# Attention loop: division of probability transposes between DMA and TensorE, and the timing of the value product

A Trainium2 kernel in Tile, reviewed for correctness before it was run.

## The reference

~~~python
import numpy as np
import jax
import jax.numpy as jnp
def _softmax(x, axis=-1):
    return jax.nn.softmax(x, axis=axis)
def _gelu(x):
    return jax.nn.gelu(x, approximate=True)
def _silu(x):
    return jax.nn.silu(x)
def _sigmoid(x):
    return jax.nn.sigmoid(x)
def _layernorm(x, axis=-1, eps=1e-05):
    m = jnp.mean(x, axis=axis, keepdims=True)
    v = jnp.var(x, axis=axis, keepdims=True)
    return (x - m) / jnp.sqrt(v + eps)
def _scatter_add(tgt, idx, src, axis=0):
    return tgt.at[idx].add(src)
def _segment_sum(src, seg, n):
    return jax.ops.segment_sum(src, seg, n)
kernel_name = 'mk_decoder_postln_d1_seqx_r4_c090d8'
def setup_inputs(seed: int=0):
    np.random.seed(seed)
    _w = jnp.asarray
    def _rec_inputs():
        import jax
        import jax.numpy as jnp
        _rk = jax.random.key(seed)
        x = -4.161e-06 + 1 * jax.random.normal(jax.random.fold_in(_rk, 1), (4, 512, 512), jnp.float32)
        _lenS = 512 - jax.random.randint(jax.random.fold_in(_rk, 7), (4,), 0, max(1, 512 // 4) + 1, jnp.int32)
        _lenS2 = 64 - jax.random.randint(jax.random.fold_in(_rk, 8), (4,), 0, max(1, 64 // 4) + 1, jnp.int32)
        _ctx_2048P = jax.random.normal(jax.random.fold_in(_rk, 11), (4, 16, 512), jnp.float32)
        _ctx_2048c = jax.random.dirichlet(jax.random.fold_in(_rk, 511), 0.3 * jnp.ones((16,), jnp.float32), (4, 64))
        _ctx_2048t = jnp.einsum('bsk,bkd->bsd', _ctx_2048c, _ctx_2048P)
        _ctx_2048t = _ctx_2048t * jax.lax.rsqrt(jnp.mean(jnp.square(_ctx_2048t)) + 1e-12) * 0.953939
        ctx_2048 = -0.000192764 + 0.999654 * (_ctx_2048t + 0.3 * jax.random.normal(jax.random.fold_in(_rk, 611), (4, 64, 512), jnp.float32))
        return (x, ctx_2048)
    x, ctx_2048 = _rec_inputs()
    def _L0_attn_setup():
        import jax, jax.numpy as jnp
        import numpy as np
        EMBED_DIM = 512
        NUM_HEADS = 32
        HEAD_DIM = EMBED_DIM // NUM_HEADS
        BATCH = 2
        SEQ_LEN = 512
        key = jax.random.key(seed)
        ks = jax.random.split(key, 5)
        scale = 1.0 / np.sqrt(EMBED_DIM)
        x = jax.random.normal(ks[0], (BATCH, SEQ_LEN, EMBED_DIM), dtype=jnp.float32)
        Wq = jax.random.normal(ks[1], (EMBED_DIM, EMBED_DIM), dtype=jnp.float32) * scale
        Wk = jax.random.normal(ks[2], (EMBED_DIM, EMBED_DIM), dtype=jnp.float32) * scale
        Wv = jax.random.normal(ks[3], (EMBED_DIM, EMBED_DIM), dtype=jnp.float32) * scale
        Wo = jax.random.normal(ks[4], (EMBED_DIM, EMBED_DIM), dtype=jnp.float32) * scale
        return {'x': x, 'Wq': Wq, 'Wk': Wk, 'Wv': Wv, 'Wo': Wo}
    _L0_attn_all = _L0_attn_setup()
    _L0_attn_in = {k: v for k, v in _L0_attn_all.items() if k in ('Wq', 'Wk', 'Wv', 'Wo')}
    del _L0_attn_all
    def _L0_xattn_setup():
        import jax, jax.numpy as jnp
        import numpy as np
        FP8_MAX = 448.0
        EPS = 1e-05
        def _fp8_roundtrip(x):
            return x.astype(jnp.float8_e4m3fn).astype(jnp.float32)
        def _div_clamp_fp8(x, scale):
            y = jnp.clip(x.astype(jnp.float32) / scale, -FP8_MAX, FP8_MAX)
            y = y.astype(jnp.bfloat16).astype(jnp.float32)
            return _fp8_roundtrip(y)
        def _ln(x, w, b):
            mu = jnp.mean(x, axis=-1, keepdims=True)
            var = jnp.mean(jnp.square(x - mu), axis=-1, keepdims=True)
            return (x - mu) * jax.lax.rsqrt(var + EPS) * w + b
        def _fp8_linear_pertensor(x, wq, w_scale, in_scale):
            xq = _div_clamp_fp8(x, in_scale)
            return jnp.einsum('bsi,oi->bso', xq * in_scale, wq) * w_scale
        def _gqa(q, k, v):
            scale = 1.0 / np.sqrt(q.shape[-1])
            scores = jnp.einsum('bsghd,btgd->bghst', q, k) * scale
            p = jax.nn.softmax(scores, axis=-1)
            return jnp.einsum('bghst,btgd->bsghd', p, v)
        key = jax.random.key(seed)
        ks = jax.random.split(key, 8)
        B, S, SC, H, NH, G, D = (2, 512, 128, 512, 16, 8, 128)
        def qw(k, out_f, in_f):
            w = jax.random.normal(k, (out_f, in_f), jnp.float32) * 0.02
            sc = jnp.max(jnp.abs(w)) / FP8_MAX
            return (_fp8_roundtrip(w / sc), sc.astype(jnp.float32))
        wq, wq_s = qw(ks[0], NH * D, H)
        wqx, wqx_s = qw(ks[1], NH * D, H)
        wk, wk_s = qw(ks[2], G * D, H)
        wv, wv_s = qw(ks[3], G * D, H)
        wproj, wp_s = qw(ks[4], H, 2 * NH * D)
        return {'hidden_states': jax.random.normal(ks[5], (B, S, H), jnp.float32), 'cond': jax.random.normal(ks[6], (B, SC, H), jnp.float32), 'ln_w': jnp.ones((H,), jnp.float32), 'ln_b': jnp.zeros((H,), jnp.float32), 'wq': wq, 'wq_scale': wq_s, 'q_in_scale': jnp.full((H,), 0.05, jnp.float32), 'wqx': wqx, 'wqx_scale': wqx_s, 'qx_in_scale': jnp.full((H,), 0.05, jnp.float32), 'wk': wk, 'wk_scale': wk_s, 'k_in_scale': jnp.full((H,), 0.05, jnp.float32), 'wv': wv, 'wv_scale': wv_s, 'v_in_scale': jnp.full((H,), 0.05, jnp.float32), 'w_kv_x': jax.random.normal(ks[7], (2 * G * D, H), jnp.float32) * 0.02, 'qln_w': jnp.ones((D,), jnp.float32), 'qln_b': jnp.zeros((D,), jnp.float32), 'kln_w': jnp.ones((D,), jnp.float32), 'kln_b': jnp.zeros((D,), jnp.float32), 'qxln_w': jnp.ones((D,), jnp.float32), 'qxln_b': jnp.zeros((D,), jnp.float32), 'kxln_w': jnp.ones((D,), jnp.float32), 'kxln_b': jnp.zeros((D,), jnp.float32), 'wproj': wproj, 'proj_w_scale': wp_s, 'proj_in_scale': jnp.asarray(0.05, jnp.float32), 'proj_smooth': jnp.full((2 * NH * D,), 0.05, jnp.float32)}
    _L0_xattn_all = _L0_xattn_setup()
    _L0_xattn_in = {k: v for k, v in _L0_xattn_all.items() if k in ('ln_w', 'ln_b', 'wq', 'wq_scale', 'q_in_scale', 'wqx', 'wqx_scale', 'qx_in_scale', 'wk', 'wk_scale', 'k_in_scale', 'wv', 'wv_scale', 'v_in_scale', 'w_kv_x', 'qln_w', 'qln_b', 'kln_w', 'kln_b', 'qxln_w', 'qxln_b', 'kxln_w', 'kxln_b', 'wproj', 'proj_w_scale', 'proj_in_scale', 'proj_smooth')}
    del _L0_xattn_all
    def _L0_ffn_setup():
        import jax, jax.numpy as jnp
        import numpy as np
        EPS = 1e-05
        def _quant_weight(w):
            scale = jnp.clip(jnp.mean(jnp.abs(w)), EPS, None)
            wq = jnp.clip(jnp.round(w / scale), -1.0, 1.0) * scale
            return w + jax.lax.stop_gradient(wq - w)
        def _quant_act(x):
            scale = 127.0 / jnp.clip(jnp.max(jnp.abs(x), axis=-1, keepdims=True), EPS, None)
            xq = jnp.clip(jnp.round(x * scale), -128.0, 127.0) / scale
            return x + jax.lax.stop_gradient(xq - x)
        def bitlinear(x, w):
            return jnp.einsum('btc,oc->bto', _quant_act(x), _quant_weight(w))
        key = jax.random.key(seed)
        k1, k2, k3 = jax.random.split(key, 3)
        B, T, C, F = (2, 1024, 512, 2048)
        x = jax.random.normal(k1, (B, T, C), dtype=jnp.float32)
        w_gate_up = jax.random.normal(k2, (2 * F, C), dtype=jnp.float32) * 0.02
        w_down = jax.random.normal(k3, (C, F), dtype=jnp.float32) * 0.02
        return {'x': x, 'w_gate_up': w_gate_up, 'w_down': w_down}
    _L0_ffn_all = _L0_ffn_setup()
    _L0_ffn_in = {k: v for k, v in _L0_ffn_all.items() if k in ('w_gate_up', 'w_down')}
    del _L0_ffn_all
    return {'x': x, 'ctx_2048': ctx_2048, 'L0_attn_Wq': _L0_attn_in['Wq'], 'L0_attn_Wk': _L0_attn_in['Wk'], 'L0_attn_Wv': _L0_attn_in['Wv'], 'L0_attn_Wo': _L0_attn_in['Wo'], 'L0_xattn_ln_w': _L0_xattn_in['ln_w'], 'L0_xattn_ln_b': _L0_xattn_in['ln_b'], 'L0_xattn_wq': _L0_xattn_in['wq'], 'L0_xattn_wq_scale': _L0_xattn_in['wq_scale'], 'L0_xattn_q_in_scale': _L0_xattn_in['q_in_scale'], 'L0_xattn_wqx': _L0_xattn_in['wqx'], 'L0_xattn_wqx_scale': _L0_xattn_in['wqx_scale'], 'L0_xattn_qx_in_scale': _L0_xattn_in['qx_in_scale'], 'L0_xattn_wk': _L0_xattn_in['wk'], 'L0_xattn_wk_scale': _L0_xattn_in['wk_scale'], 'L0_xattn_k_in_scale': _L0_xattn_in['k_in_scale'], 'L0_xattn_wv': _L0_xattn_in['wv'], 'L0_xattn_wv_scale': _L0_xattn_in['wv_scale'], 'L0_xattn_v_in_scale': _L0_xattn_in['v_in_scale'], 'L0_xattn_w_kv_x': _L0_xattn_in['w_kv_x'], 'L0_xattn_qln_w': _L0_xattn_in['qln_w'], 'L0_xattn_qln_b': _L0_xattn_in['qln_b'], 'L0_xattn_kln_w': _L0_xattn_in['kln_w'], 'L0_xattn_kln_b': _L0_xattn_in['kln_b'], 'L0_xattn_qxln_w': _L0_xattn_in['qxln_w'], 'L0_xattn_qxln_b': _L0_xattn_in['qxln_b'], 'L0_xattn_kxln_w': _L0_xattn_in['kxln_w'], 'L0_xattn_kxln_b': _L0_xattn_in['kxln_b'], 'L0_xattn_wproj': _L0_xattn_in['wproj'], 'L0_xattn_proj_w_scale': _L0_xattn_in['proj_w_scale'], 'L0_xattn_proj_in_scale': _L0_xattn_in['proj_in_scale'], 'L0_xattn_proj_smooth': _L0_xattn_in['proj_smooth'], 'L0_ffn_w_gate_up': _L0_ffn_in['w_gate_up'], 'L0_ffn_w_down': _L0_ffn_in['w_down']}
def reference(x, ctx_2048, L0_attn_Wq, L0_attn_Wk, L0_attn_Wv, L0_attn_Wo, L0_xattn_ln_w, L0_xattn_ln_b, L0_xattn_wq, L0_xattn_wq_scale, L0_xattn_q_in_scale, L0_xattn_wqx, L0_xattn_wqx_scale, L0_xattn_qx_in_scale, L0_xattn_wk, L0_xattn_wk_scale, L0_xattn_k_in_scale, L0_xattn_wv, L0_xattn_wv_scale, L0_xattn_v_in_scale, L0_xattn_w_kv_x, L0_xattn_qln_w, L0_xattn_qln_b, L0_xattn_kln_w, L0_xattn_kln_b, L0_xattn_qxln_w, L0_xattn_qxln_b, L0_xattn_kxln_w, L0_xattn_kxln_b, L0_xattn_wproj, L0_xattn_proj_w_scale, L0_xattn_proj_in_scale, L0_xattn_proj_smooth, L0_ffn_w_gate_up, L0_ffn_w_down):
    import jax
    import jax.numpy as jnp
    def _L0_attn_ref(x, Wq, Wk, Wv, Wo):
        import jax, jax.numpy as jnp
        import numpy as np
        EMBED_DIM = 512
        NUM_HEADS = 32
        HEAD_DIM = EMBED_DIM // NUM_HEADS
        BATCH = 2
        SEQ_LEN = 512
        q = jnp.einsum('bse,ef->bsf', x, Wq)
        k = jnp.einsum('bse,ef->bsf', x, Wk)
        v = jnp.einsum('bse,ef->bsf', x, Wv)
        qT = jnp.swapaxes(q, 1, 2)
        kT = jnp.swapaxes(k, 1, 2)
        vT = jnp.swapaxes(v, 1, 2)
        attn_scores = jnp.einsum('bes,bfs->bef', qT, kT) / np.sqrt(HEAD_DIM)
        attn_weights = jax.nn.softmax(attn_scores, axis=-1)
        attn_output = jnp.einsum('bef,bfs->bes', attn_weights, vT)
        attn_output = jnp.swapaxes(attn_output, 1, 2)
        return jnp.einsum('bse,ef->bsf', attn_output, Wo)
    def _L0_xattn_ref(hidden_states, cond, ln_w, ln_b, wq, wq_scale, q_in_scale, wqx, wqx_scale, qx_in_scale, wk, wk_scale, k_in_scale, wv, wv_scale, v_in_scale, w_kv_x, qln_w, qln_b, kln_w, kln_b, qxln_w, qxln_b, kxln_w, kxln_b, wproj, proj_w_scale, proj_in_scale, proj_smooth):
        import jax, jax.numpy as jnp
        import numpy as np
        FP8_MAX = 448.0
        EPS = 1e-05
        def _fp8_roundtrip(x):
            return x.astype(jnp.float8_e4m3fn).astype(jnp.float32)
        def _div_clamp_fp8(x, scale):
            y = jnp.clip(x.astype(jnp.float32) / scale, -FP8_MAX, FP8_MAX)
            y = y.astype(jnp.bfloat16).astype(jnp.float32)
            return _fp8_roundtrip(y)
        def _ln(x, w, b):
            mu = jnp.mean(x, axis=-1, keepdims=True)
            var = jnp.mean(jnp.square(x - mu), axis=-1, keepdims=True)
            return (x - mu) * jax.lax.rsqrt(var + EPS) * w + b
        def _fp8_linear_pertensor(x, wq, w_scale, in_scale):
            xq = _div_clamp_fp8(x, in_scale)
            return jnp.einsum('bsi,oi->bso', xq * in_scale, wq) * w_scale
        def _gqa(q, k, v):
            scale = 1.0 / np.sqrt(q.shape[-1])
            scores = jnp.einsum('bsghd,btgd->bghst', q, k) * scale
            p = jax.nn.softmax(scores, axis=-1)
            return jnp.einsum('bghst,btgd->bsghd', p, v)
        b, s, _ = hidden_states.shape
        sc = cond.shape[1]
        d = qln_w.shape[0]
        nh = wq.shape[0] // d
        g = wk.shape[0] // d
        hpg = nh // g
        ln_out = _ln(hidden_states, ln_w, ln_b)
        q = _fp8_linear_pertensor(ln_out, wq, wq_scale, q_in_scale).reshape(b, s, g, hpg, d)
        q = _ln(q, qln_w, qln_b)
        k = _fp8_linear_pertensor(ln_out, wk, wk_scale, k_in_scale).reshape(b, s, g, d)
        k = _ln(k, kln_w, kln_b)
        v = _fp8_linear_pertensor(ln_out, wv, wv_scale, v_in_scale).reshape(b, s, g, d)
        core = _gqa(q, k, v).reshape(b, s, nh * d)
        qx = _fp8_linear_pertensor(ln_out, wqx, wqx_scale, qx_in_scale).reshape(b, s, g, hpg, d)
        qx = _ln(qx, qxln_w, qxln_b)
        kvx = jnp.einsum('bsi,oi->bso', cond, w_kv_x)
        kx, vx = jnp.split(kvx, 2, axis=-1)
        kx = _ln(kx.reshape(b, sc, g, d), kxln_w, kxln_b)
        vx = vx.reshape(b, sc, g, d)
        xout = _gqa(qx, kx, vx).reshape(b, s, nh * d)
        cat = jnp.concatenate([core, xout], axis=-1)
        catq = _div_clamp_fp8(cat, proj_smooth)
        return jnp.einsum('bsi,oi->bso', catq, wproj) * (proj_in_scale * proj_w_scale)
    def _L0_ffn_ref(x, w_gate_up, w_down):
        import jax, jax.numpy as jnp
        import numpy as np
        EPS = 1e-05
        def _quant_weight(w):
            scale = jnp.clip(jnp.mean(jnp.abs(w)), EPS, None)
            wq = jnp.clip(jnp.round(w / scale), -1.0, 1.0) * scale
            return w + jax.lax.stop_gradient(wq - w)
        def _quant_act(x):
            scale = 127.0 / jnp.clip(jnp.max(jnp.abs(x), axis=-1, keepdims=True), EPS, None)
            xq = jnp.clip(jnp.round(x * scale), -128.0, 127.0) / scale
            return x + jax.lax.stop_gradient(xq - x)
        def bitlinear(x, w):
            return jnp.einsum('btc,oc->bto', _quant_act(x), _quant_weight(w))
        h = bitlinear(x, w_gate_up)
        a, b = jnp.split(h, 2, axis=-1)
        h = jax.nn.silu(a) * b
        return bitlinear(h, w_down)
    x = _layernorm(x + _L0_attn_ref(x, L0_attn_Wq, L0_attn_Wk, L0_attn_Wv, L0_attn_Wo), axis=-1)
    x = _layernorm(x + _L0_xattn_ref(x, ctx_2048, L0_xattn_ln_w, L0_xattn_ln_b, L0_xattn_wq, L0_xattn_wq_scale, L0_xattn_q_in_scale, L0_xattn_wqx, L0_xattn_wqx_scale, L0_xattn_qx_in_scale, L0_xattn_wk, L0_xattn_wk_scale, L0_xattn_k_in_scale, L0_xattn_wv, L0_xattn_wv_scale, L0_xattn_v_in_scale, L0_xattn_w_kv_x, L0_xattn_qln_w, L0_xattn_qln_b, L0_xattn_kln_w, L0_xattn_kln_b, L0_xattn_qxln_w, L0_xattn_qxln_b, L0_xattn_kxln_w, L0_xattn_kxln_b, L0_xattn_wproj, L0_xattn_proj_w_scale, L0_xattn_proj_in_scale, L0_xattn_proj_smooth), axis=-1)
    x = _layernorm(x + _L0_ffn_ref(x, L0_ffn_w_gate_up, L0_ffn_w_down), axis=-1)
    return x
_drawn_inputs = setup_inputs
def setup_inputs(seed=0):
    import zlib
    import numpy as np
    out = dict(_drawn_inputs(seed))
    spreads = {'L0_xattn_ln_w': (1.0, 0.588),
     'L0_xattn_ln_b': (0.0, 0.1),
     'L0_xattn_q_in_scale': (0.05000000074505806, 0.6),
     'L0_xattn_qx_in_scale': (0.05000000074505806, 0.6),
     'L0_xattn_k_in_scale': (0.05000000074505806, 0.6),
     'L0_xattn_v_in_scale': (0.05000000074505806, 0.6),
     'L0_xattn_qln_w': (1.0, 0.6),
     'L0_xattn_qln_b': (0.0, 0.8),
     'L0_xattn_kln_w': (1.0, 0.6),
     'L0_xattn_kln_b': (0.0, 0.8),
     'L0_xattn_qxln_w': (1.0, 0.6),
     'L0_xattn_qxln_b': (0.0, 0.621),
     'L0_xattn_kxln_w': (1.0, 0.6),
     'L0_xattn_kxln_b': (0.0, 0.8),
     'L0_xattn_proj_smooth': (0.05000000074505806, 0.2)}
    factors = {}
    for name, (base, spread) in spreads.items():
        noise = np.random.default_rng([zlib.crc32(name.encode()), seed]).standard_normal(out[name].shape)
        drawn = base * np.exp(spread * noise) if base else spread * noise
        out[name] = jnp.asarray(drawn.astype(out[name].dtype))
    for name, factor in factors.items():
        out[name] = (out[name] * factor).astype(out[name].dtype)
    return out
~~~

## The kernel before

This version deadlocked:

~~~text
DeadlockException: Deadlock detected!
Tile x_10857 (needed by I-10861, InstDMACopy from kernel.py::75) is waiting for a slot of tag 'x' (without tag= or offset=, a tile's tag is its name) of pool 'xres' (bufs=8); all of that tag's slots are held by x_4436, x_4437, x_4438, x_4439, x_7647, x_7648, x_7649, x_7650.
Tile raw_8694 (needed by I-8695, InstDMACopy from kernel.py::795) is waiting for a slot of tag 'raw' (without tag= or offset=, a tile's tag is its name) of pool 'raws' (bufs=1); all of that tag's slots are held by raw_8482.
Tile kxT_9351 (needed by I-9352, InstDMACopy from kernel.py::700) is waiting for a slot of tag 'kxT' (without tag= or offset=, a tile's tag is its name) of pool 'cross' (bufs=2); all of that tag's slots are held by kxT_8543, kxT_8799.
Tile wb_9356 (needed by I-9357, InstDMACopy from kernel.py::749) is waiting for a slot of tag 'wp' of pool 'wpp' (bufs=1); all of that tag's slots are held by wb_8548.
Tile wl_8985 (needed by I-8989, InstDMACopy from kernel.py::601) is waiting for a slot of tag 'wl' (without tag= or offset=, a tile's tag is its name) of pool 'wts' (bufs=8); all of that tag's slots are held by wl_8450, wl_8451, wl_8452, wl_8453, wl_8736, wl_8737, wl_8738, wl_8739.
Tile vx_9353 (needed by I-9354, InstDMACopy from kernel.py::703) is waiting for a slot of tag 'vx' (without tag= or offset=, a tile's tag is its name) of pool 'cross' (bufs=2); all of that tag's slots are held by vx_8545, vx_8801.
[cut]
~~~

Parts that the change does not touch are left out, as marked.

~~~python
import math
from contextlib import ExitStack
import concourse.bass as bass
import concourse.tile as tile
from concourse import mybir
from concourse._compat import with_exitstack
from concourse.masks import make_identity
F32 = mybir.dt.float32
BF16 = mybir.dt.bfloat16
I32 = mybir.dt.int32
U16 = mybir.dt.uint16
F32R = mybir.dt.float32r
AF = mybir.ActivationFunctionType
ALU = mybir.AluOpType
AX = mybir.AxisListType
PSUM = bass.MemoryType.PSUM
P = 128
B, S, C = 4, 512, 512
SC = 64
NT = B * S // P
TPB = S // P
KC = C // P
G, HPG, D = 8, 2, 128
NH = G * HPG
F = 2048
FC = F // P
EPS = 1e-5
RND = 1.5 * 2.0**23
LN_W, LN_B = 0, 4
IN_SCALE = 8
SMOOTH = 24
QLN_W, QLN_B, QXLN_W, QXLN_B, KLN_W, KLN_B, KXLN_W, KXLN_B = range(56, 64)
NPAR = 64
WQ_S, WQX_S, WK_S, WV_S, PW_S, PIN_S = range(6)
# ... lines 35 to 53 left out
):
    nc = tc.nc
    sm_scale = 1.0 / math.sqrt(D)
    GP = G // 2
    nc.scalar.preload_act_table_set("natural_log_exp_and_others")
    def pool_in(stack, name, bufs, **kw):
        return stack.enter_context(tc.tile_pool(name=name, bufs=bufs, **kw))
    L, R = dict(side="left", reuse_waits="tile"), dict(side="right", reuse_waits="tile")
# ... lines 62 to 65 left out
    ident = const.tile([P, P], F32, name="ident")
    make_identity(nc, ident)
    nhalf = const.tile([P, 8], F32, name="nhalf")
    nc.vector.memset(nhalf, -0.5)
    x1d = [keep.tile([P, C], F32, name=f"x1d{t}", tag=f"x1d{t}") for t in range(NT)]
    x2d = [keep.tile([P, C], F32, name=f"x2d{t}", tag=f"x2d{t}") for t in range(NT)]
    def load_x(b, src, queue=nc.gpsimd, pool=xres):
        xb = [pool.tile([P, C], F32, name="x", tag="x") for _ in range(TPB)]
        for i in range(TPB):
            queue.dma_start(xb[i], src(b * TPB + i))
        return xb
    def rstd_of(var, scale=1.0):
        n = var.shape[1]
        y = small.tile([P, n], F32, name="rstd", tag=f"rstd{n}")
        nc.gpsimd.tensor_scalar(y, var, scale, EPS, ALU.mult, ALU.add)
        nc.gpsimd.tensor_tensor(y, y, nhalf[:, :n], ALU.pow)
        return y
    def transpose4(dst, src, idn):
        for c in range(4):
            nc.tensor.transpose(dst[:, c, :], src[:, c * P : (c + 1) * P], idn)
    par_t = const.tile([P, NPAR], F32, name="par_t")
    scal_t = const.tile([P, 6], F32, name="scal_t")
    inv_t = const.tile([P, SMOOTH + 2 * NH - IN_SCALE], F32, name="inv_t")
    psc_t = const.tile([P, 1], F32, name="psc_t")
    lsc_t = const.tile([P, 16], F32, name="lsc_t")
    qp_t = const.tile([P, 4], F32, name="qp_t")
    mag_t = const.tile([P, 48], F32, name="mag_t")
    tsc_t = const.tile([P, 2], F32, name="tsc_t")
    tinv_t = const.tile([P, 2], F32, name="tinv_t")
    rest_t = const.tile([P, 4 * G], F32, name="rest_t")
    flag_t = const.tile([P, 1], I32, name="flag_t")
    nrnd = const.tile([P, 1], F32, name="nrnd")
    nc.vector.memset(nrnd, -RND)
    ones = const.tile([P, P], F32, name="ones")
    nc.vector.memset(ones, 1.0)
    ident_h = const.tile([P, P], BF16, name="ident_h")
# ... lines 102 to 111 left out
    class Later:
        def __init__(self):
            self.todo, self.slot = [], 0
        def add(self, ready, due, cost, f):
            at = sum(1 for e in self.todo if e[0] <= self.slot + due)
            self.todo.insert(at, (self.slot + due, self.slot + ready, cost, f))
        def run(self, room):
            for e in list(self.todo):
                due, ready, cost, f = e
                if ready <= self.slot and (room > 0 or due <= self.slot):
                    self.todo.remove(e)
                    room -= cost
# ... lines 124 to 132 left out
    def ln_tiles():
        return [small.tile([P, TPB, k], F32, name=f"x_ln{k}", tag=f"x_ln{k}", bufs=3) for k in (6, 2)]
# ... lines 135 to 143 left out
    def round_later(y, dst, due):
        n = y.shape[1]
        add, ms = later.add, []
        def exponent():
            ms.append(fqp.tile([P, n], BF16, name="fq_m", bufs=2))
# ... lines 149 to 157 left out
    class Inputs:
        def __init__(self, b, xb=None, then=lambda t: None):
            xb = xb or load_x(b, lambda t: x1d[t], nc.sync)
            xbs[b] = xb
            self.qa = qas[b] = {}
            self.lns = [None] * KC
            self.xh = xh = [hat.tile([P, C], F32, name="xh", tag="hat") for _ in range(TPB)]
# ... lines 165 to 168 left out
        def turn(self, c):
            pt = ps_t.tile([P, 4, P], F32, name="pt", tag="pt")
            for i in range(TPB):
                nc.tensor.transpose(pt[:, i, :], self.xh[i][:, c * P : (c + 1) * P], ident)
            def copy():
                ln = self.lns[c] = lnp.tile([P, S], F32, name="lnT")
# ... lines 175 to 179 left out
        def quantise(self, w, c0, due=1):
            def begin():
                if c0 == 0:
                    self.qa[w] = quants.tile([P, KC, S], F32R, name="qa", tag="qa")
                y = fqp.tile([P, 2 * S], BF16, name="fq_y", bufs=4)
# ... lines 185 to 192 left out
    wl_d = {
        (gp, w, c): keep.tile([P, 2, C], F32, name="wl_d", tag=f"wl{gp}_{w}_{c}")
        for gp in range(GP) for w in range(3) for c in range(KC)
    }
    wb_d = [keep.tile([P, 8, C], BF16, name="wb_d", tag=f"wb{gp}") for gp in range(GP)]
    kx_d = {(pr, g): keep.tile([P, P], F32, name="kx_d", tag=f"kx{pr}_{g}") for pr in range(2) for g in range(G)}
    vx_d = {(pr, g): keep.tile([P, D], F32, name="vx_d", tag=f"vx{pr}_{g}") for pr in range(2) for g in range(G)}
# ... lines 200 to 208 left out
    w_q, w_k, w_vT, w_o = (wA.tile([P, KC, C], F32, name=n, tag=n) for n in ("wq1", "wk1", "wvT", "wo1"))
# ... lines 210 to 222 left out
    def act(name):
        return actA.tile([P, 4, C], F32, name=name, tag="act")
    def product(lhs, rhs, n=C):
        ps = psA.tile([P, C], F32, name="psA_", tag="psA")
        for c in range(4):
            nc.tensor.matmul(ps[:, :n], lhsT=lhs(c), rhs=rhs(c), start=(c == 0), stop=(c == 3))
        return ps[:, :n]
    class Feature:
        def __init__(self, b):
            self.b = b
            self.xb = load_x(b, lambda t: x[t * P : (t + 1) * P, :], nc.sync, xA if b == 2 else xres)
        def gram(self):
            self.g = act("gram")
# ... lines 236 to 240 left out
        def gram_by_rows(self):
            self.g = act("gram")
            def products():
                ps = [psA.tile([P, C], F32, name="psA_", tag="psA") for _ in range(KC)]
                for i in range(TPB):
                    for r in range(KC):
# ... lines 247 to 249 left out
                        )
                return ps
            def copies(ps):
                for r in range(KC):
                    nc.scalar.copy(self.g[:, r, r * P :], ps[r][:, : C - r * P])
            yield products, copies
        def mirror(self, r, at_once=False):
            pt = ps_t.tile([P, 4, P], F32, name="ptA", tag="pt")
# ... lines 258 to 263 left out
            if at_once:
                copy()
            else:
                early.append(copy)
        def turn(self, i):
# ... lines 269 to 271 left out
        def chain(self, name, lhs, rhs):
            dst = act(name)
            setattr(self, name, dst)
            for f in range(KC)[:: -1 if name == "h" else 1]:
                yield lambda: product(
                    lambda e: lhs[:, e, f * P : (f + 1) * P], lambda e: rhs[:, e, :]
                ), lambda ps: nc.scalar.copy(dst[:, f, :], ps)
        def scores(self):
            self.a = act("a1")
            def softmax(e, ps):
                nm = small.tile([P, 1], F32, name="nm")
                rs = small.tile([P, 1], F32, name="rsum")
# ... lines 284 to 295 left out
        def output(self):
            ln, due = ln_tiles(), 2 if self.b + 1 < B else 26
            def add(i, ps):
                nc.vector.tensor_tensor(self.xb[i], ps, self.xb[i], ALU.add)
# ... lines 300 to 302 left out
            def store(i):
                nc.sync.dma_start(x1d[self.b * TPB + i], self.xb[i])
                if i == TPB - 1 and self.b == 0:
                    later.add(0, 1, 0.0, first_inputs)
            for i in range(TPB):
# ... lines 308 to 310 left out
    def turn_rows(src, dst, i):
        pt = ps_t.tile([P, 4, P], F32, name="ptA", tag="pt")
# ... lines 313 to 324 left out
    def prepare_linear(gp, w, c):
        gs = slice(2 * gp, 2 * gp + 2)
        r = prep.tile([P, 4, D], F32, name="wr", bufs=WR)
        if w < 2:
            src = wqkv[gs, :, c, QX0 * w : QX0 * w + 256].rearrange("g p n -> p g n")
            nc.sync.dma_start(r.rearrange("p (g h) d -> p g (h d)", g=2), src)
        else:
            for j in range(2):
                src = wqkv[gs, :, c, K0 + j * D : K0 + (j + 1) * D]
                nc.sync.dma_start(r[:, 2 * j : 2 * j + 2, :], src.rearrange("g p n -> p g n"))
        m = 4 if w < 2 else 2
        def center():
            mean = small.tile([P, m], F32, name="w_mean", tag=f"w_mean{m}")
# ... lines 338 to 343 left out
        def parts():
            for j, n, k in ((0, 4, w),) if w < 2 else ((0, 2, 2), (2, 2, 3)):
                yield (
                    slice(j * D, (j + n) * D), r[:, j : j + n, :].rearrange("p h d -> p (h d)"),
                    lsc_t[:, 4 * k + c : 4 * k + c + 1],
                )
        def first():
            d = prep.tile([P, 2, C], F32R, name="wd", bufs=3)
# ... lines 352 to 362 left out
    def prepare_proj(g, j):
        r = prep.tile([P, C], F32, name="wr", bufs=WR)
        nc.sync.dma_start(r, wproj[g, :, j, :])
        def convert():
            d = prep.tile([P, C], BF16, name="wb")
# ... lines 368 to 375 left out
    def ternary_mean(w, n, j, i, at):
        r = prep.tile([P, C], F32, name="wr", bufs=WR)
        nc.sync.dma_start(r, w[j, :, i * C : (i + 1) * C])
        def add_up():
            nc.scalar.activation(r, r, AF.Abs, accum_out=mag_t[:, at : at + 1])
            finished()
        later.add(LAG, LAG + 2, 0.0, add_up)
    LAG, WR = 4, 10
# ... lines 384 to 387 left out
    def load_context(g):
        wkv.append(prep.tile([P, KC, 2 * D], F32, name="wkv"))
        nc.gpsimd.dma_start(wkv[-1], wkvx[g])
    def context(*gs):
        def products(g):
            w = wkv.pop(0)
            pss = [psA.tile([P, C], F32, name="psA_", tag="psA") for _ in range(2)]
# ... lines 395 to 400 left out
            if g + 2 < G:
                load_context(g + 2)
            return pss
        def copies(g, pss):
            for pr, ps in enumerate(pss):
                st6 = small.tile([P, 6], F32, name="kx_st")
                mv = small.tile([P, 2], F32, name="kx_mv")
                nc.vector.bn_stats(st6, ps[:, :D])
                nc.vector.bn_aggr(mv, st6)
                kv = prep.tile([P, 2, D], F32, name="kv", bufs=4)
# ... lines 411 to 420 left out
    def turn_context():
        pt = ps_t.tile([P, 4, P], F32, name="ptA", tag="pt")
# ... lines 423 to 426 left out
        def copy():
            kT = prep.tile([P, 4, P], F32, name="kxT", bufs=1)
# ... lines 429 to 436 left out
    linear_jobs = [
        lambda gp=gp, w=w, c=c: prepare_linear(gp, w, c)
        for gp in range(GP) for w in (2, 0, 1) for c in range(KC)
    ]
    proj_jobs = [lambda g=g, j=j: prepare_proj(g, j) for g in range(G) for j in range(4)]
# ... lines 442 to 449 left out
    def run(part, extra=(), own=0.0):
        extra = list(extra)
        for multiply, take in part:
            run_early()
            ps = multiply()
            later.run(3.0 - own - 0.6 * bool(extra))
            if later.slot > 3 and own < 1.0:
                begin(side_jobs)
                if later.slot % 2:
                    begin(sums)
            if extra:
                extra.pop(0)()
            elif steps and own < 0.85:
                steps.pop(0)()
            take(ps)
            later.slot += 1
    in_order = ctx.enter_context(ExitStack())
    in_order.enter_context(tc.manual_schedule(engines={mybir.EngineType.PE}))
# ... lines 468 to 478 left out
    for pr in range(2):
        t = prep.tile([P, KC, 2, SC], F32, name="cT", tag=f"cT{pr}", bufs=1)
# ... lines 481 to 492 left out
    for b in range(B):
        me, nxt = fa[b], fa[b + 1] if b + 1 < B else None
        if nxt:
            run(nxt.gram(), 3 * nothing + [turn_context])
        else:
            run(context(6, 7), (), 1.5)
        if b + 2 < B:
            fa.append(Feature(b + 2))
        run(me.chain("m", me.a, w_o), each(nxt.mirror, (1, 2, 3)) if nxt else ())
        run(me.chain("z", w_vT, me.m), each(me.turn, range(4)) if nxt else [turn_context])
        if nxt:
            run(nxt.chain("h", nxt.g, w_k))
        run(me.output(), (), 0.8)
        if nxt:
            run(nxt.scores(), () if b + 2 < B else each(nxt.turn, range(4)), 0.9)
            if b < 2:
                run(context(2 * b + 2, 2 * b + 3), (), 1.5)
    while under_way[0] or side_jobs or sums or early or steps:
        run_early()
        later.run(3.0)
        begin(side_jobs)
        begin(sums)
        if steps:
            steps.pop(0)()
        later.slot += 1
    in_slots.close()
    tots = []
    def totals():
        for of in (mag_t[:, :32], mag_t[:, 32:], rest_t):
            tots.append(small.tile([P, 1], F32, name="t_tot"))
            nc.vector.tensor_reduce(tots[-1], of, AX.X, ALU.add)
    def totals_of_all():
        pm = ps_mm.tile([P, C], F32, name="pm", tag="mm")
# ... lines 526 to 536 left out
    def open_attention(stack, right, wl, v, p, pt, cq, wp, raw):
# ... lines 538 to 545 left out
        wpp = pool_in(stack, "wpp", wp, **L)
        hat = pool_in(stack, "hat", 8 if raw else 4, **L)
        hatk = pool_in(stack, "hatk", 4, **L) if raw else hat
        if raw:
            raws = pool_in(stack, "raws", 1, **L)
# ... lines 551 to 558 left out
    def statistics():
        while fresh:
            unit, w, i, ps = fresh.pop(0)
            n = 2 if w == 2 else 4
            stt = small.tile([P, n, 3], F32, name="qk_st", tag=f"qk_st{n}")
            for j in range(n // 2):
# ... lines 565 to 569 left out
    def scale(but=0):
        while len(unscaled) > but:
            unit, w, n, ps, y = unscaled.pop(0)
            xn = (hat if n == 4 else hatk).tile([P, n, D], F32, name="xn", tag="hat")
# ... lines 574 to 578 left out
    def flush():
        statistics()
        scale()
        while early or later.todo:
            run_early()
            later.run(0)
            later.slot += 1
    def head_inv(col):
        at = SMOOTH - IN_SCALE + col
        return inv_t[:, at : at + 1]
    class Unit:
        def __init__(self, u):
            self.b, self.gp = divmod(u, GP)
            self.xn = {0: [], 1: [], 2: []}
            self.qT, self.qxT, self.kT = [], [], []
# ... lines 594 to 597 left out
        def load_linear(self, w):
            ws = [wts.tile([P, 2, C], F32R, name="wl", tag="wl") for _ in range(KC)]
            for c in range(KC):
                nc.sync.dma_start(ws[c].bitcast(F32), wl_d[self.gp, w, c])
            return ws
        def linear(self, w, i):
            if i == 0:
# ... lines 605 to 609 left out
            ps = ps_mm.tile([P, C], F32, name="pl", tag="mm")
            for a, at, n in ((2, 0, 256), (3, 256, 256)) if w == 2 else ((w, 0, C),):
                for c in range(KC):
                    for k in range(2):
                        nc.tensor.matmul(
                            ps[:, at : at + n], lhsT=self.qa[a][:, c, ts],
                            rhs=self.ws[c][:, k, at : at + n],
                            start=(c == 0 and k == 0), stop=(c == KC - 1 and k == 1),
                        )
            fresh.append((self, w, i, ps))
            if w == 2:
                self.val.append(vals.tile([P, 2 * D], F32, name="val"))
                nc.scalar.copy(self.val[i], ps[:, 2 * D :])
        def turn(self, w, j):
            dst, (name, n) = (self.qT, self.qxT, self.kT)[w], turned_as[w]
            if w == 2:
                sc, bi = par_t[:, KLN_W : KLN_W + 1], par_t[:, KLN_B : KLN_B + 1]
            else:
                sc, bi = qp_t[:, 2 * w : 2 * w + 1], qp_t[:, 2 * w + 1 : 2 * w + 2]
            pt = ps_t.tile([P, 4, P], F32, name="pt", tag="pt")
            for i in range(TPB):
                nc.tensor.transpose(pt[:, i, :], self.xn[w][i][:, j, :], ident)
            def copy():
                t = qkp.tile([P, S], F32, name=name, tag=name, bufs=n)
# ... lines 634 to 638 left out
        def score(self, h, i):
            self.ps = ps_s.tile([P, S], F32, name="ps", tag="pt")
# ... lines 641 to 644 left out
            self.nm = small.tile([P, 1], F32, name="nm")
            nc.vector.tensor_reduce(self.nm, self.ps, AX.X, ALU.max, negate=True)
        def exponents(self):
            self.p = prob.tile([P, S], F32, name="p", tag="p")
            self.rs = small.tile([P, 1], F32, name="rsum")
# ... lines 650 to 653 left out
        def part(self):
            p2 = planes.tile([P, 2, S], U16, name="p2", bufs=1)
            nc.gpsimd.tensor_copy(p2, self.p.bitcast(U16).rearrange("p (k h) -> p h k", h=2))
            return p2
        def send(self, p2):
            t2 = planes.tile([P, 2 * TPB, P], U16, name="t2", bufs=2)
            nc.sync.dma_start(t2, p2.rearrange("p h k -> p (h k)"), transpose=True)
            return t2
        def receive(self, i, t2):
            self.open_turned()
# ... lines 664 to 667 left out
        def open_turned(self):
            if self.pT is None:
                self.pT = probT.tile([P, TPB, S], F32, name="pT")
        def turn_score(self, i, p):
            self.open_turned()
            pt = ps_t.tile([P, 4, P], F32, name="pt", tag="pt")
            transpose4(pt, p, ident)
            nc.scalar.copy(self.pT[:, :, i * P : (i + 1) * P], pt)
        def value(self, h):
            po = ps_mm.tile([P, S], F32, name="po", tag="mm")
# ... lines 678 to 685 left out
        def finish(self, half, j, h, po):
            if h == 0:
                self.half[half] = fqp.tile([P, 2 * S], BF16, name="fq_y", bufs=4)
# ... lines 689 to 691 left out
            if h == 1:
                q = catq.tile([P, 2, S], BF16 if parts == 1 else F32R, name="cq")
                round_later(y, q.rearrange("p h s -> p (h s)"), 1)
                self.cq[j, half] = q
        def load_context(self, j):
            g = 2 * self.gp + j
            pr, bh = self.b // 2, (self.b % 2) * SC
            self.kx[j] = cross.tile([P, SC], F32, name="kxT")
            nc.sync.dma_start(self.kx[j], kx_d[pr, g][:, bh : bh + SC])
            self.vx[j] = cross.tile([P, D], F32, name="vx")
            for h in range(HPG):
                nc.sync.dma_start(self.vx[j][h * SC : (h + 1) * SC, :], vx_d[pr, g][bh : bh + SC, :])
        def context_scores(self, j):
            ps = ps_mm.tile([P, S], F32, name="psx", tag="mm")
# ... lines 706 to 710 left out
            def copy():
                self.sx = cross.tile([P, S], F32, name="sx", tag="pxT", bufs=1)
                nc.scalar.copy(self.sx, ps)
            early.append(copy)
        def context_softmax(self):
            ps = ps_s.tile([P, TPB, P], F32, name="psr", tag="pt")
            transpose4(ps, self.sx, ident)
            mx = small.tile([P, TPB * HPG], F32, name="mx")
            rs = small.tile([P, TPB * HPG], F32, name="rsx")
            ps3 = ps.rearrange("p i (h t) -> p (i h) t", h=HPG)
            wide = lambda t: t.unsqueeze(2).broadcast_to([P, TPB * HPG, SC])
            def exponents():
                p3 = self.p3 = prob.tile([P, TPB * HPG, SC], F32, name="p3", tag="p3", bufs=1)
# ... lines 724 to 732 left out
        def context_turn(self):
            pt = ps_t.tile([P, 4, P], F32, name="pt", tag="pt")
            transpose4(pt, self.p3.rearrange("p a t -> p (a t)"), ident)
            def copy():
                self.pxT = cross.tile([P, S], F32, name="pxT", tag="pxT", bufs=1)
                nc.scalar.copy(self.pxT, pt.rearrange("p i s -> p (i s)"))
            early.append(copy)
        def context_values(self, j):
            for h in range(HPG):
                po = ps_mm.tile([P, S], F32, name="po", tag="mm")
# ... lines 743 to 745 left out
        def load_out(self, pairs=()):
            if parts == 1:
                wb = wpp.tile([P, 8, C], BF16, name="wb", tag="wp")
                nc.sync.dma_start(wb, wb_d[self.gp])
                self.wp = [(wb[:, k, :],) for k in range(8)]
                return
            self.wp = [None] * 8
            for k in (4 * j + 2 * half + h for j, half in pairs for h in range(HPG)):
                r = wpp.tile([P, C], F32, name="wr", tag="wr", bufs=1)
                nc.sync.dma_start(r, wproj[2 * self.gp + k // 4, :, k % 4, :])
                w = wpp.tile([P, 2, C], F32R, name="wp", tag="wp")
# ... lines 757 to 759 left out
        def out(self, i, pairs, first=True, last=True):
            if first:
                self.pp[i] = ps_mm.tile([P, C], F32, name="pp", tag="mm")
# ... lines 763 to 767 left out
            for n, (q, w) in enumerate(terms):
                nc.tensor.matmul(
                    pp, lhsT=q, rhs=w, start=(first and n == 0), stop=(last and n == len(terms) - 1)
                )
            if not last:
                return
            done = self.gp == GP - 1 and pairs[-1] == (1, 0)
            xb = xbs[self.b]
            if i == 0 and done:
                self.ln = ln_tiles()
            def add():
                nc.vector.scalar_tensor_tensor(xb[i], pp, psc_t, xb[i], ALU.mult, ALU.add)
                if done:
                    later.add(0, 2, 0.9, lambda: ln_statistics(xb[i], i, *self.ln))
                if done and i == TPB - 1:
                    later.add(0, 2, 0.0, lambda: ln_apply(self.ln[1], xb, xb, store))
            def store(t):
                nc.sync.dma_start(x2d[self.b * TPB + t], xb[t])
            later.add(1, 1, 0.8, add)
    PAIRS = (0, 0), (0, 1), (1, 1), (1, 0)
    gu, dn = [], []
    ternary = [(wgu, j, 0) for j in range(8)] + [(wdn, j, 1) for j in range(4)]
    tern_d = [keep.tile([P, 4 * C], BF16, name="tern_d", tag=f"tern{k}") for k in range(12)]
    def prepare_ternary(k, part):
        src, j, mean = ternary[k]
        cols = slice(part * C, (part + 1) * C)
        r = raws.tile([P, C], F32, name="raw")
        nc.sync.dma_start(r, src[j][:, cols])
        def last():
            nc.vector.tensor_scalar(r, r, -1.0, RND, ALU.max, ALU.add)
            early.append(finish)
        def finish():
            t = raws.tile([P, C], BF16, name="tern")
            nc.scalar.activation(t, r, AF.Identity, bias=nrnd)
            nc.sync.dma_start(tern_d[k][:, cols], t)
        later.add(1, 2, 0.3, lambda: nc.vector.tensor_scalar(
            r, r, tinv_t[:, mean : mean + 1], 1.0, ALU.mult, ALU.min))
        later.add(2, 3, 0.3, last)
    NU = B * GP
    xbs[0] = load_x(0, lambda t: x1d[t], nc.sync)
    units = {0: Unit(0)}
    inputs_of = {}
    in_slots = ExitStack()
    in_slots.enter_context(tc.manual_schedule(engines={
        mybir.EngineType.DVE, mybir.EngineType.Activation, mybir.EngineType.Pool}))
    def warm(*pieces):
        run_early()
        for f, *a in pieces:
            f(*a)
        statistics()
        scale(1)
        later.run(0)
        later.slot += 1
    me = units[0]
    for i in range(TPB):
        warm((me.linear, 2, i))
    for i in range(TPB):
        warm((me.linear, 1, i), *[[(totals,)], [(totals_of_all,)], [], []][i])
    for i, (w, j) in enumerate(((2, 0), (2, 1), (1, 0), (1, 1))):
        warm((me.linear, 0, i), (me.turn, w, j))
    units[1] = Unit(1)
    warm((me.turn, 1, 2), (units[1].linear, 2, 0))
    warm((me.turn, 1, 3))
    warm((me.turn, 0, 0))
    def plan(u):
        me, last, nxt = units[u], units.get(u - 1), units.get(u + 1)
        pl = {s: [] for s in range(16)}
        def add(s, f, *a):
            pl[s].append(lambda: f(*a))
        if nxt:
            for s, w, i in LINEARS[u == 0 :]:
                add(s, nxt.linear, w, i)
        if u == 0:
            for j in range(1, 4):
                add(j, me.turn, 0, j)
        else:
            add(0, me.turn, 0, 3)
            for j in range(4):
                add(1 + j, me.turn, 1, j)
        if nxt:
            for s, w, j in TURNS:
                add(s, nxt.turn, w, j)
        for j, (l, a, r, t, v) in enumerate(CONTEXT):
            add(l, me.load_context, j)
            add(a, me.context_scores, j)
            add(r, me.context_softmax)
            add(t, me.context_turn)
            add(v + (not nxt), me.context_values, j)
        if last:
            if nxt:
                add(1, last.load_out)
            last.pp = {}
            for i, s in enumerate(OUT if nxt else (5, 9)):
                add(s, last.out, i, PAIRS)
        if not (me.gp == GP - 2 and me.b + 1 < B) and len(prepared) < 12:
            for part in range(4):
                add(4 * part, prepare_ternary, len(prepared), part)
            prepared.append(u)
        b = me.b + 1
        if me.gp == GP - 2 and b < B:
            add(0, lambda: inputs_of.update({b: Inputs(b)}))
            for c in range(KC):
                add(5 + c, lambda c=c: inputs_of[b].turn(c))
            quants_at = ((6, 2, 0, 3), (8, 2, 2, 3), (10, 3, 0, 3), (12, 3, 2, 2), (14, 0, 0, 5))
        elif me.gp == GP - 1 and b < B:
            quants_at = ((2, 0, 2, 3), (4, 1, 0, 3), (7, 1, 2, 3))
        else:
            quants_at = ()
        for s, *how in quants_at:
            add(s, lambda how=how: inputs_of[b].quantise(*how))
        return pl
    prepared = []
    LINEARS = (
        (0, 2, 0), (1, 2, 1), (2, 2, 2), (4, 2, 3), (5, 0, 0), (6, 0, 1), (8, 0, 2), (9, 0, 3),
        (10, 1, 0), (12, 1, 1), (13, 1, 2), (14, 1, 3),
    )
    TURNS = (10, 2, 0), (12, 2, 1), (13, 0, 0), (14, 0, 1), (15, 0, 2)
    CONTEXT = (1, 4, 5, 9, 10), (6, 8, 9, 13, 14)
    OUT = 6, 8, 9, 12
    def by_dma(u):
        if u == NU - 1:
            return ()
        return (0,) if u % GP == 3 and u < NU - GP else (0, 1)
    scored = []
    parted = []
    on_way = []
    heads = []
    for u in range(NU):
        if 0 < u < NU - 1:
            units[u + 1] = Unit(u + 1)
        me = units[u]
        pl = plan(u)
        for s in range(16):
            h, i = divmod(s, TPB)
            run_early()
            me.score(h, i)
            scale()
            if parted:
                m, k, p2 = parted.pop()
                on_way.append((m, k, m.send(p2)))
            at = 3 if u < NU - 1 else 2
            if i == at and heads:
                me.exponents()
                m, k = heads.pop(0)
                m.value(k)
            if scored and scored[0][0] <= later.slot - (1 if i == 2 else 2):
                m, *k = scored.pop(0)[1:]
                m.turn_score(*k)
            if i != at or u + h == 0:
                me.exponents()
            if i not in by_dma(u):
                scored.append((later.slot, me, i, me.p))
            if i == TPB - 1:
                heads.append((me, h))
            for f in pl[s]:
                f()
            later.run(0.9)
            me.quotients()
            if i in by_dma(u):
                parted.append((me, i, me.part()))
            statistics()
            later.run(0.9)
            if on_way and i in (0,1) and (u or h or i == 3):
                m, *a = on_way.pop(0)
                m.receive(*a)
            later.slot += 1
            if u == NU - 1 and s == 0:
                right.close()
                right = ctx.enter_context(ExitStack())
                wf = pool_in(ctx, "wf", 1, **R)
                units[u - 1].load_out()
                wpp = pool_in(right, "wpp_end", 1, **R)
                catq_end = pool_in(right, "catq_end", 4, **R)
                me.load_out()
                for k in range(12):
                    t = wf.tile([P, 4 * C], BF16, name=f"tern_{k}", tag=f"tern_{k}")
                    nc.sync.dma_start(t, tern_d[k])
                    (gu if k < 8 else dn).append(t)
            if u == NU - 1 and s == 3:
                catq = catq_end
    me, last = units[NU - 1], units[NU - 2]
    me.pp = {}
    run_early()
    for m, *a in on_way:
        m.receive(*a)
    for n, (_, m, *k) in enumerate(scored):
        m.turn_score(*k)
        last.out(2 + n, PAIRS)
    later.run(9)
    me.value(3)
    later.slot += 1
    run_early()
    later.run(0)
    for i in range(3):
        me.out(i, PAIRS[:3], True, False)
    later.slot += 1
    for _ in range(3):
        run_early()
        later.run(9)
        later.slot += 1
    for i in range(TPB):
        if i == 3:
            me.out(i, PAIRS)
        else:
            me.out(i, PAIRS[3:], False, True)
    flush()
    in_slots.close()
    right.close()
    st.close()
    inputs.close()
    def feed_forward():
        with ExitStack() as st:
            pool = lambda name, bufs, **kw: st.enter_context(tc.tile_pool(name=name, bufs=bufs, **kw))
            act = pool("act", 3, reuse_waits="tile")
            ps_h = pool("ps_h", 5, space=PSUM)
            ps_f = pool("ps_f", 1, space=PSUM)
            ps_d = pool("ps_d", 2, space=PSUM)
            def largest(src, name):
                sc = small.tile([P, 1], F32, name=name)
                nc.vector.tensor_reduce(sc, src, AX.X, ALU.max, apply_absolute_value=True)
                return sc
            def factors(sc, name, w_scale):
                inv = small.tile([P, 1], F32, name=f"{name}_inv")
                ds = small.tile([P, 1], F32, name=f"{name}_ds")
                nc.vector.tensor_scalar(sc, sc, EPS, 1.0 / 127.0, ALU.max, ALU.mult)
                nc.vector.reciprocal(inv, sc)
                nc.vector.tensor_tensor(ds, sc, w_scale, ALU.mult)
                return inv, ds
            def integers(dst, tmp, src, inv, engine=nc.gpsimd):
                engine.tensor_scalar(tmp, src, inv, RND, ALU.mult, ALU.add)
                engine.tensor_scalar(dst, tmp, 1.0, -RND, ALU.mult, ALU.add)
            class Token:
                def __init__(self, t):
                    self.t = t
                    self.x = xres.tile([P, C], F32, name="x", tag="x")
                    nc.sync.dma_start(self.x, x2d[t])
                def scale_in(self):
                    self.inv, self.ds = factors(largest(self.x, "xi_sc"), "xi", tsc_t[:, 0:1])
                def round_in(self):
                    self.xi = act.tile([P, C], BF16, name="xi_i")
                    integers(self.xi, act.tile([P, C], F32, name="xi_r"), self.x, self.inv)
                def turn_in(self):
                    self.xiT = act.tile([P, KC, P], BF16, name="xiT")
                    if self.t > 0:
                        nc.sync.dma_start(self.xiT, self.xi, transpose=True)
                        return
                    pt = ps_f.tile([P, 4, P], BF16, name="ptf")
                    transpose4(pt, self.xi, ident_h)
                    nc.scalar.copy(self.xiT, pt)
                def up(self, j):
                    if j == 0:
                        self.h = act.tile([P, F], F32, name="h")
                    pg = ps_h.tile([P, C], F32, name="pg", tag="ph")
                    pu = ps_h.tile([P, C], F32, name="pu", tag="ph")
# ... lines 1022 to 1030 left out
                def largest_mid(self, k):
                    sc = largest(self.h[:, 2 * k * C : 2 * (k + 1) * C], f"hi_sc{k}")
                    if k == 0:
                        self.sc = sc
                    else:
                        nc.vector.tensor_tensor(sc, sc, self.sc, ALU.max)
                        self.inv2, self.ds2 = factors(sc, "hi", tsc_t[:, 1:2])
                def round_mid(self, k):
                    if k == 0:
                        self.hi, self.hiT = act.tile([P, F], BF16, name="hi_i"), []
                    cs = slice(2 * k * C, 2 * (k + 1) * C)
                    integers(
                        self.hi[:, cs], self.h[:, cs], self.h[:, cs], self.inv2,
                        nc.vector if self.t == NT - 1 and k else nc.gpsimd,
                    )
                def turn_mid(self, k):
                    ht = act.tile([P, 8, P], BF16, name="hiT", bufs=4)
                    nc.sync.dma_start(ht, self.hi[:, 2 * k * C : 2 * (k + 1) * C], transpose=True)
                    self.hiT.append(ht)
                def down(self):
                    self.pd = ps_d.tile([P, C], F32, name="pd", tag="pd")
# ... lines 1052 to 1057 left out
                def add(self):
                    nc.vector.scalar_tensor_tensor(self.x, self.pd, self.ds2, self.x, ALU.mult, ALU.add)
                    st6 = small.tile([P, 6], F32, name="y_st")
                    self.mv = small.tile([P, 2], F32, name="y_mv")
# ... lines 1062 to 1074 left out
            for t in range(NT + 3):
# ... lines 1076 to 1079 left out
                if done:
                    done.add()
                if last and t <= NT:
                    last.round_mid(1)
                    last.turn_mid(1)
                for j in range(4):
                    if me:
                        me.up(j)
                    if j == 0 and later:
                        later.scale_in()
                        later.round_in()
                        later.turn_in()
                    if j == 1 and me:
                        me.largest_mid(0)
                    if j == 2 and done:
                        done.finish()
                if back:
# ... lines 1097 to 1106 left out
    with tc.If(rest > 0):
# ... lines 1108 to 1112 left out
        for b in range(B):
# ... lines 1114 to 1118 left out
            for w in range(4):
                for c in (0, 2):
                    new.quantise(w, c)
                    flush()
            for gp in range(GP):
                me = Unit(b * GP + gp)
                me.pp = {}
                for w in (2, 0, 1):
                    for i in range(TPB):
                        me.linear(w, i)
                        flush()
                    for j in range(2 if w == 2 else 4):
                        me.turn(w, j)
                        flush()
# ... lines 1133 to 1157 left out
def _layout(i):
    import numpy as np
    def a(name):
        return np.asarray(i[name])
    def xa(name):
        return a("L0_xattn_" + name)
    def cols(v):
        return v.reshape(-1, P).T
    def heads(w, n):
        return w.reshape(G, n, KC, P).transpose(0, 3, 2, 1)
    cx = a("ctx_2048").reshape(2, 2, SC, KC, P).transpose(0, 4, 3, 1, 2)
    kvx = xa("w_kv_x").reshape(2, G * D, C)
# ... lines 1170 to 1202 left out
    }
    return {k: np.ascontiguousarray(v) for k, v in arrays.items()}
def kernel(**inputs):
    import concourse.bacc as _bacc
# ... lines 1207 to 1209 left out
    args = [
        nc.dram_tensor(name, v.shape, mybir.dt.from_np(v.dtype), kind="ExternalInput").ap()
        for name, v in arrays.items()
    ]
    args.append(nc.dram_tensor("out_0_dram", (B * S, C), F32, kind="ExternalOutput").ap())
    with tile.TileContext(nc) as tc:
        decoder_layer(tc, *args)
    r = _run(nc, [arrays], core_ids=[0])
    return r.results[0]["out_0_dram"].reshape(B, S, C)
~~~

## The change

Units with `u % GP >= 2` outside the last batch send only block 0 of each head's probabilities through the split, DMA-transpose and merge path. The other three blocks are transposed on TensorE. In those units the previous head's value product moves from step 3 to step 2, so its `pT` slot is free before the new head's first TensorE-transposed block arrives at step 3. Each TensorE transpose now comes exactly two slots after its score, which removes the early transpose at `i == 2`.

~~~diff
--- before.py
+++ after.py
@@ -883,12 +883,14 @@
     )
     TURNS = (10, 2, 0), (12, 2, 1), (13, 0, 0), (14, 0, 1), (15, 0, 2)
     CONTEXT = (1, 4, 5, 9, 10), (6, 8, 9, 13, 14)
     OUT = 6, 8, 9, 12
+    def halved(u):
+        return u % GP >= 2 and u < NU - GP
     def by_dma(u):
         if u == NU - 1:
             return ()
-        return (0,) if u % GP == 3 and u < NU - GP else (0, 1)
+        return (0,) if halved(u) else (0, 1)
     scored = []
     parted = []
     on_way = []
     heads = []
@@ -904,14 +906,14 @@
             scale()
             if parted:
                 m, k, p2 = parted.pop()
                 on_way.append((m, k, m.send(p2)))
-            at = 3 if u < NU - 1 else 2
+            at = 2 if u == NU - 1 or halved(u) else 3
             if i == at and heads:
                 me.exponents()
                 m, k = heads.pop(0)
                 m.value(k)
-            if scored and scored[0][0] <= later.slot - (1 if i == 2 else 2):
+            if scored and scored[0][0] == later.slot - 2:
                 m, *k = scored.pop(0)[1:]
                 m.turn_score(*k)
             if i != at or u + h == 0:
                 me.exponents()
~~~

## The check

The check is the build for the chip, then a run in the instruction-level simulator with its race detector on. The run must end, and the outputs must be finite and agree with the reference within bounds. The ways it can end:

A. it passes
B. a data race: two accesses to the same memory (SBUF, PSUM or DRAM) that nothing orders, a PSUM bank conflict among them
C. a semaphore race: a wait that different increments can meet, or an increment or clear that is not ordered with a wait and can change what the wait sees
D. deadlock or hang: instructions wait on each other for ever, whether the build finds the cycle, the simulator stops, or the run times out
E. NaN or inf turns up in an output or on the way
F. wrong values: finite, but they differ from the reference by more than the check allows
G. a read of memory that was never written or still holds another tile's data, or an access out of bounds
H. the build refuses the kernel: no space, an operand or instruction that the hardware rules do not allow, or a check of the builder such as low-precision accumulation
I. the chip stops the program with an error

## The review, before the run

**What the change repairs.** The earlier report stops in unit 3, around its first steps: `wl_8450`, `kxT_8543` and `raw_8482` are never released. At u=3, s=2 the old rule turned block 1 and opened a new `pT` while unit 2's last `pT` waited for `value` at s=3. This points to one `pT` slot. Now block 1 is turned at i=3, after `value` at i=2, so that opening is in order.

**`scored` queue: safe.** At most one entry is added per slot, and `later.slot` rises by one per step. The head is therefore popped exactly two slots later, and `== later.slot - 2` cannot skip one. Two entries remain after the last unit, matching `last.out(2 + n, PAIRS)`.

**`heads` and `exponents`: safe.** `heads` holds one entry whenever `i == at` beyond the first head. Each step calls `exponents` once, also across the change from at=3 to at=2 and back.

**`on_way` queue: least trustworthy.** The drain is unchanged: `if on_way and i in (0,1) and (u or h or i == 3)`. It assumes two entries per head. `receive` names no head; `open_turned` allocates only if `self.pT is None`, otherwise the data goes into whatever `pT` the unit has open.

Trace of u=2, the first halved unit, entered with unit 1's blocks [a0, a1]:
- s=0 receives a0. s=1 sends c0(h0) and receives a1, leaving [c0(h0)].
- s=2 runs `value` for unit 1's last head. s=3 opens unit 2's `pT` for head 0.
- s=4 receives c0(h0); the queue is empty.
- s=5 sends c0(h1), and the same step receives it. `pT` still belongs to head 0, whose `value` is at s=6. Head 0's columns 0:128 are overwritten with head 1's probabilities.
- s=9 puts c0(h2) into head 1's `pT`; s=13 puts c0(h3) into head 2's.
- s=15 opens head 3's `pT`. Its block 0 has already been consumed.
- u=3, s=0 has nothing to receive. At s=1 the only entry is c0 of unit 3, and `m` is `units[3]`, so it opens another tile.
- u=3, s=2 runs `value(3)` of unit 2. Blocks 1 to 3 were written by `turn_score`; `pT[:, :, 0:128]` was never written in this tile.

The value product takes all 512 query columns of `pT` as its `rhs`, so it reads that block. In a reused slot those bytes still belong to an earlier head's tile, and the simulator refuses such a read. The value mixing in heads 0 to 2 would show only in the final comparison, which comes later.

**Deadlock risk.** At u=3, s=1 the merge asks for a `pT` slot before the old tile's reader at s=2. TensorE needs only one score bank and one `po` bank to reach that reader, and earlier copies are already queued, so this should resolve.

At u=4 the merge is again at s=1, but at=3 there, so the reader is two steps away. With the merge on GpSimd, TensorE should still get through: the score maximum and the exponentials do not queue behind it. On VectorE or ScalarE, held PSUM slots could close a cycle at build. The merge's engine is not shown, so this remains the main rival.

**Other checks.**
- `p2` (one slot) is written at i=0 and sent at i=1; `t2` has two slots and at most two live tiles. Safe.
- DMA transposes are all issued on `nc.sync`, so no second transpose stream appears.
- Tile orders the overwriting merge before the later `value`, so this is not a race.
- Shapes and dtypes do not change. No new pool is added, so space is unchanged.
- Unwritten bytes in a reused slot are more likely refused than read as NaN.

Chances: A 6%, B 2%, C 1%, D 27%, E 3%, F 9%, G 50%, H 1%, I 1%.

Forecast: G.

## The result

The version read memory that it had not written, or went out of bounds.

~~~text
RuntimeError: Attempt to read data for sbuf tensor pT_5211 (id: 1038) accessed memory that's potentially conflicting with
  - pT_5015 (line 670, id: 1000)
~~~

## The repair

A later version passed the same check. Against the failing version:

~~~diff
--- before.py
+++ after.py
@@ -900,19 +900,19 @@
         me = units[u]
         pl = plan(u)
         for s in range(16):
             h, i = divmod(s, TPB)
             run_early()
             me.score(h, i)
             scale()
             if parted:
                 m, k, p2 = parted.pop()
-                on_way.append((m, k, m.send(p2)))
+                on_way.append((later.slot, m, k, m.send(p2)))
             at = 2 if u == NU - 1 or halved(u) else 3
             if i == at and heads:
                 me.exponents()
                 m, k = heads.pop(0)
                 m.value(k)
             if scored and scored[0][0] == later.slot - 2:
                 m, *k = scored.pop(0)[1:]
                 m.turn_score(*k)
             if i != at or u + h == 0:
@@ -923,20 +923,20 @@
                 heads.append((me, h))
             for f in pl[s]:
                 f()
             later.run(0.9)
             me.quotients()
             if i in by_dma(u):
                 parted.append((me, i, me.part()))
             statistics()
             later.run(0.9)
-            if on_way and i in (0,1) and (u or h or i == 3):
-                m, *a = on_way.pop(0)
+            if on_way and on_way[0][0] <= later.slot - 3:
+                _, m, *a = on_way.pop(0)
                 m.receive(*a)
             later.slot += 1
             if u == NU - 1 and s == 0:
                 right.close()
                 right = ctx.enter_context(ExitStack())
                 wf = pool_in(ctx, "wf", 1, **R)
                 units[u - 1].load_out()
                 wpp = pool_in(right, "wpp_end", 1, **R)
                 catq_end = pool_in(right, "catq_end", 4, **R)
@@ -944,19 +944,19 @@
                 for k in range(12):
                     t = wf.tile([P, 4 * C], BF16, name=f"tern_{k}", tag=f"tern_{k}")
                     nc.sync.dma_start(t, tern_d[k])
                     (gu if k < 8 else dn).append(t)
             if u == NU - 1 and s == 3:
                 catq = catq_end
     me, last = units[NU - 1], units[NU - 2]
     me.pp = {}
     run_early()
-    for m, *a in on_way:
+    for _, m, *a in on_way:
         m.receive(*a)
     for n, (_, m, *k) in enumerate(scored):
         m.turn_score(*k)
         last.out(2 + n, PAIRS)
     later.run(9)
     me.value(3)
     later.slot += 1
     run_early()
     later.run(0)
~~~

## Which parts matter

Each of these was run through the same check:

- only the part of the repair at lines 953 to 953 (from `for m, *a in on_way:`) of the failing version: read memory that it had not written, or went out of bounds, as before
- the repair without its part at lines 953 to 953 (from `for m, *a in on_way:`) of the failing version: passed the check

## Why

The fault is the receive rule, which the change left alone while halving, in units 2, 6 and 10, the number of messages it serves:

`if on_way and i in (0,1) and (u or h or i == 3):`

It fires at steps 0 and 1 of every head after the very first, if anything is queued, and takes whatever is first in `on_way`. It keeps each block with its own head while every head sends two blocks, because then the queue runs one head behind. With `return (0,) if halved(u) else (0, 1)` a halved unit sends one block per head, and from head 1 of unit 2 on the receive at step 1 takes a block sent in that same step.

`receive` names no head. It calls `open_turned`, which allocates only `if self.pT is None`, so the block goes into whichever `pT` the unit has open.

Counted for u=2, the first halved unit:
- s=0 and s=1 receive unit 1's last two blocks. Block 0 of head 0 is sent at s=1.
- s=3: `turn_score` of block 1 opens head 0's `pT`. s=4 receives head 0's block 0, and the queue is empty.
- s=5: head 1's block 0 is sent and received at once, into head 0's tile. `value(0)` comes at s=6.
- s=9 and s=13 put the block 0 of heads 2 and 3 into the tiles of heads 1 and 2.
- s=15 opens head 3's `pT`. Its block 0 is already spent.
- u=3, s=0 has nothing to receive. s=1 receives unit 3's own block 0, which goes to `units[3]`.
- u=3, s=2: `value(3)` of unit 2 reads a tile whose columns 0:128 nobody wrote.

The bytes under those columns belong to an earlier `pT` in the same slot. That matches the message: a read of one `pT` conflicts with another, allocated at line 670, the `probT.tile` line in `open_turned`. By this count, that tile is the first with an unwritten block. The queue stays one entry short afterwards, so units 4 and 5 also misplace block 0.

The unit-3 case `(0,)` existed before the change, so by the same count the misplacement was already latent there. That version deadlocked before it could show.

The repair records the send slot, `on_way.append((later.slot, m, k, m.send(p2)))`, and receives only when `on_way[0][0] <= later.slot - 3`. Head 1's block 0, sent at s=5, is received at s=8, after head 1's tile opens at s=7 and before `value(1)` at s=10. Head 3's block, sent at s=13, arrives at u=3, s=0, before the read at s=2. For units that send two blocks, sends at steps 1 and 2 are received at steps 0 and 1 of the next head, as intended. The new test also makes the exception for the very first head unnecessary.

This is a cure. The misplaced blocks of heads 0 to 2 were wrong values behind the refused read, and the repaired version agrees with the reference.

The tail line `for _, m, *a in on_way:` has nothing to do with it. Alone it leaves the failure, and the repair without it passes. The last unit sends nothing, so `on_way` is empty by its s=1 and the tail loop has no trips. The other edits, the tag, the test and the unpacking, were run only together.

Not settled: which trip `pT_5211` belongs to, how many slots `probT` has, and whether a distance other than 3 works. The body of `receive` after `open_turned` and the line that closes `pT` in `value` are left out; the trace takes the close to be in `value`.

## On a chip

It would do harm: the value product would use head 1's block 0 in head 0, and so on, and whatever the slot held for head 3, giving wrong outputs without an error. This rests on the code's order of sends, receives and `value` calls; no chip run is shown.

## The review in hindsight

The review forecast G and had the cause. The deciding step was to count `on_way` entries through unit 2 rather than trust the unchanged drain: "s=5 sends c0(h1), and the same step receives it", then on to "`pT[:, :, 0:128]` was never written in this tile". The repair changes exactly that drain.

It also ranked the failures correctly: the refused read before the value mixing of heads 0 to 2.

Three limits are real but small. The trace of the receives goes no further than the first merge of unit 4, although the short queue carries on through unit 4 and into unit 5. The earlier deadlock is placed in unit 3, but the report's `x` sets (4436, 7647, 10857) lie 3211 and 3210 ids apart, as loads at u=2, 6 and 10 would, which points to unit 7; both units have the same `(0,)` rule. And the 27% for a build deadlock, from the merge asking for a slot one or two steps before its reader, did not come about: the program was built and reached the read.

## What to carry to other kernels

When a change alters how many messages a producer sends per trip, recount every consumer whose rule is a fixed step pattern; here one block per head made a two-receives-per-head drain run one head early. A receive that writes into "whatever tile is open" has no guard against this, so place each message between the opening and the reader of its own tile. In the passing version the receive is tied to the age of the message, and a distance of 3 puts the blocks in their own tiles for one and for two blocks per head; if the steps of the opening or the reader move, count again. A repair that clears one failure may only expose an older one behind it, so trace past the point where the last run stopped.
